# A change to a kernel

A Trainium2 kernel in raw Bass. Each change is traced through the code before it is run; then its result is given, and at the end why.

## The inputs

From the reference program:

~~~python
kernel_name = 'mk_adaln_attn_ffn_d2_seqx_r8_2a09cc'
~~~

The reference program's inputs, by name, type and shape:

~~~text
x: float32 [32, 32, 256]
itok_B_1_198: int32 [32]
itok_B_0_7: int32 [32]
cond_1: float32 [32, 1]
itok_Bx257_0_4111: int32 [32, 257]
itok_B_37_3939: int32 [32]
L0_cond_weights: float32 [200, 32, 32]
L0_attn_ln_g: float32 [256]
L0_attn_ln_b: float32 [256]
L0_attn_Wq: float32 [256, 256]
L0_attn_bq: float32 [256]
L0_attn_Wk: float32 [256, 256]
L0_attn_bk: float32 [256]
L0_attn_Wv: float32 [256, 256]
L0_attn_bv: float32 [256]
L0_attn_Wo: float32 [256, 256]
L0_attn_bo: float32 [256]
L0_cond2_Wg: float32 [256, 1024]
L0_cond2_Wu: float32 [256, 1024]
L0_cond2_Wd: float32 [1024, 256]
L0_cond2_Ag: float32 [8, 256, 16]
L0_cond2_Bg: float32 [8, 16, 1024]
L0_cond2_Au: float32 [8, 256, 16]
L0_cond2_Bu: float32 [8, 16, 1024]
L0_cond2_Ad: float32 [8, 1024, 16]
L0_cond2_Bd: float32 [8, 16, 256]
L0_ffn_w_gate: float32 [1024, 256]
L0_ffn_w_up: float32 [1024, 256]
L0_ffn_w_down: float32 [256, 1024]
L1_cond_Wq: float32 [256, 256]
L1_cond_Wk: float32 [256, 256]
L1_cond_Wv: float32 [256, 256]
L1_cond_Wo: float32 [256, 256]
L1_attn_Wq: float32 [256, 256]
L1_attn_Wk: float32 [256, 256]
L1_attn_Wv: float32 [256, 256]
L1_attn_Wo: float32 [256, 256]
L1_attn_bank_weights: float32 [16, 4]
L1_attn_memories: float32 [4, 16, 16, 16]
L1_attn_memory_norms: float32 [4, 16, 16]
L1_cond2_Wq: float32 [256, 256]
L1_cond2_Wk: float32 [128, 256]
L1_cond2_Wv: float32 [128, 256]
L1_cond2_Wo: float32 [256, 256]
L1_cond2_q_norm_scale: float32 [32]
L1_cond2_k_norm_scale: float32 [32]
L1_cond2_k_blocks: float32 [4112, 4, 16, 32]
L1_cond2_v_blocks: float32 [4112, 4, 16, 32]
L1_ffn_Wr: float32 [16, 256]
L1_ffn_bias: float32 [16]
L1_ffn_Wg: float32 [16, 256, 128]
L1_ffn_Wu: float32 [16, 256, 128]
L1_ffn_Wd: float32 [16, 128, 256]
L1_ffn_sWg: float32 [256, 128]
L1_ffn_sWu: float32 [256, 128]
L1_ffn_sWd: float32 [128, 256]
~~~

## The kernel

This version passes the check below. Parts that the changes do not touch are left out, as marked.

~~~python
import itertools
from contextlib import ExitStack
import numpy as np
import concourse.bass as bass
from concourse import mybir
F32 = mybir.dt.float32
F32R = mybir.dt.float32r
I32 = mybir.dt.int32
U32 = mybir.dt.uint32
ALU = mybir.AluOpType
ACT = mybir.ActivationFunctionType
AXX = mybir.AxisListType.X
P = 128
B, S, D = 32, 32, 256
T = B * S
KC = D // P
NT = T // P
HALF = T // 2
NH, HD = 16, 16
HID = 1024
# ... lines 21 to 160 left out
def program(nc, small_at, x_tok_d, x_feat_d, mix_table, small_d, ints_d, wA_d, wB_d, wF_d, wG_d, wL_d, wP_d,
            cache, wR_d, wE_d, out):
    new_kv = nc.dram_tensor("new_kv", [T, 2 * P], F32).ap()
# ... lines 164 to 166 left out
    with ExitStack() as ctx:
        sems = {}
        def sem(name):
            if name not in sems:
                sems[name] = ctx.enter_context(nc.semaphore(name))
            return sems[name]
# ... lines 173 to 176 left out
        xT = sb("xT", KC * T)[:, :].rearrange("p (c t) -> p c t", c=KC)
        wbig = sb("wbig", wF_d.shape[1] + wG_d.shape[1])
        wbig_at = nc.sbuf_base - 4 * wbig.shape[1]
# ... lines 180 to 183 left out
        work = sb("work", 22016)
# ... lines 185 to 187 left out
        ps = ctx.enter_context(nc.psum_tensor("ps", [P, 8, 512], F32))
# ... lines 189 to 191 left out
        def cut(t, at, n):
            return t[:, at:at + n]
# ... lines 194 to 229 left out
        new_row = small_buf(NGT)
        new_rowi = int_buf(NGT)
        thr = small_buf(NT)
        coef = small_buf(1)
        rms = small_buf(NT * 12)
        ang = small_buf(NT * 16)
        angk = small_buf(NT * 16)
        angc = small_buf(NT * 16)
        tokpos = small_buf(NT)
        def split_buf(name, base, at, cols):
            return nc.alloc_sbuf_tensor_at(name, [P, cols], F32R, offset=base + 4 * at)[:, :]
        n_int = ints_d.shape[1] - NT - 1 - 2 * NT
        token_id = ints[:, n_int:n_int + 2 * NT]
        no_token = ints[:, n_int + 2 * NT:n_int + 2 * NT + 1]
        blank = cut(wmid, 5504, ROW)
        xs = split_buf("x_split", work_at, 13312, 4096).rearrange("p (s c t) -> p s c t", s=2, c=KC)
        gus = split_buf("gate_up_split", work_at, 17408, 3072).rearrange("p (r s m n) -> p r s m n", r=2, s=2, m=6)
        dns = split_buf("down_split", work_at, 20480, 1536).rearrange("p (r s n) -> p r s n", r=2, s=2)
# ... lines 248 to 254 stand in the diff
        zs = [split_buf(name, work_at, at, 2048).rearrange("p (m t) -> p m t", m=2)
              for name, at in (("z_hi", 6656), ("z_lo", 0))]
        zdown = cut(work, 8704, 512)
        zmid = [hid[:, 0, :], hid[:, 1, :], hid[:, 2, :], zdown]
        ATT_TOTAL = dict(k_done=4, q_done=4, v_done=4, k_kept=16, q_kept=8, v_kept=8, scores_done=4, scaled=NT,
                         max_done=NT, shifted=NT, exp_done=NT, sum_done=NT, rec_done=NT, normed=NT, turned=NT, placed=3 * NT,
                         placed_last=NT, pv_done=NT, o_kept=NT, proj_done=4, out=4)
        K_BANK, V_BANK, Q_BANK_ATT = 4, 5, 6
        O_BANK = (7, 5, 7, 4, 0, 1, 0, 1)
        class Attention:
            def __init__(self, inp, w_at, in_ready, load, biased, out_to):
                self.inp, self.in_ready, self.load, self.biased, self.out_to = inp, in_ready, load, biased, out_to
                w = cut(wmid, w_at, 2048).rearrange("p (m c o) -> p m c o", m=4, c=KC)
                self.wq, self.wk, self.wv, self.wo = [w[:, m] for m in range(4)]
                self.k_ops, self.q_ops = (2 * KC, KC) if biased else (2, 1)
                self.second_input = None
                self.beside_tensor = self.beside_vector = self.beside_scalar = None
            def s(self, name):
                return sem("att_" + name)
            def wait(self, engine, name, count):
                engine.wait_ge(self.s(name), count + (0 if self.biased else ATT_TOTAL[name]))
            def tensor(self, pe):
                s, inp = self.s, self.inp
                def project(w, q, bank, done):
                    for c in range(KC):
                        for k in range(KC):
                            mm = nc.tensor.matmul(ps[:, bank, c * D:(c + 1) * D], w[:, k, c * P:(c + 1) * P],
                                                  inp[:, k, q * D:(q + 1) * D], start=(k == 0), stop=(k == KC - 1))
# ... lines 283 to 291 left out
                def value_rows(q):
                    if q:
                        self.wait(pe, "v_kept", 2 * q)
                    for g in (2 * q, 2 * q + 1):
                        for k in range(KC):
                            mm = nc.tensor.matmul(ps[:, V_BANK, (g % 2) * D:(g % 2 + 1) * D],
                                                  inp[:, k, g * P:(g + 1) * P], self.wv[:, k, :],
# ... lines 299 to 328 left out
                def out_rows(n, c):
# ... lines 330 to 332 left out
                    for k in range(KC):
                        mm = nc.tensor.matmul(ps[:, 2 + c, :], self.wo[:, k, c * P:(c + 1) * P],
                                              attT[:, k, n * HALF:(n + 1) * HALF], start=(k == 0), stop=(k == KC - 1))
# ... lines 336 to 383 left out
            def vector(self, dve):
# ... lines 385 to 424 left out
                def keep_projection(n):
                    for c in range(KC):
                        self.wait(dve, "proj_done", 2 * n + c + 1)
                        to = self.out_to[:, c, n * HALF:(n + 1) * HALF]
# ... lines 429 to 458 left out
            def scalar(self, act):
# ... lines 460 to 487 left out
                def place(g):
# ... lines 489 to 491 left out
                    for j in range(3):
                        q = slice(32 * j, 32 * j + 32)
                        nc.scalar.activation(pdiag[q, g % 2, :, q], scor[q, g % 4, :].rearrange("p (h k) -> p h k", h=NH),
                                             ACT.Copy).then_inc(s("placed"), 1)
                def keep_output(g):
                    self.wait(act, "pv_done", g + 1)
                    nc.scalar.activation(attT[:, :, g * P:(g + 1) * P],
                                         ps[:, O_BANK[g], 0:D].rearrange("p (c t) -> p c t", c=KC),
                                         ACT.Copy).then_inc(s("o_kept"), 1)
# ... lines 501 to 544 left out
                    q = slice(96, 128)
                    self.wait(pool, "turned", g + 1)
                    self.wait(pool, "normed", min(g + 2, NT))
                    if g >= 2:
                        self.wait(pool, "pv_done", g - 1)
                    nc.gpsimd.tensor_copy(pdiag[q, g % 2, :, q],
                                          scor[q, g % 4, :].rearrange("p (h k) -> p h k", h=NH)).then_inc(s("placed_last"), 1)
                for g in range(NT + 2):
                    if g >= 3:
                        self.wait(pool, "placed_last", g - 2)
                    if g < NT and g not in (4, 6):
                        shift(g)
                    if 1 <= g <= NT:
                        normalize(g - 1)
                    if g >= 2:
                        place_last(g - 2)
                    if g in (4, 6):
                        self.wait(pool, "placed_last", g - 1)
                        shift(g)
# ... lines 564 to 570 stand in the diff
                self.add, self.out_to = add, out_to
# ... lines 572 to 577 stand in the diff
                if lora:
                    self.units = [(n, p) for n in range(2) for p in range(nj)]
                    self.splits = [j for n in range(2) for j in self.blocks]
                else:
                    self.units = [(n, p) for p in range(nj) for n in range(2)]
                    self.splits = self.blocks
                self.n_units, self.n_splits = len(self.units), len(self.splits)
                self.dn_cols = D + P if lora else D
                self.gu_chunks = 2 * KC + 2 if lora else 2 * KC
            def s(self, name):
                return sem("ffn_" + name)
            def count(self, name, n):
                for layer in self.earlier:
                    n += (4 if name in ("out", "x_hi", "x_lo") else
                          layer.n_splits if name in ("gu_hi", "gu_lo", "dn_hi", "dn_lo") else
                          0 if name in ("z_done", "z_ready", "z_hi", "z_lo", "zd_ready", "sum_done") else layer.n_units)
                return n
            def wait(self, engine, name, n):
                engine.wait_ge(self.s(name), self.count(name, n))
# ... lines 597 to 600 left out
            def tensor(self, pe):
                s, inp = self.s, self.inp
                pe.wait_ge(sem(self.load), 48 if self.lora else 16)
                if self.lora:
                    for n in range(2):
                        pe.wait_ge(sem(self.in_ready[0]), self.in_ready[1] + 2 * n + 2)
                        for m in range(2):
                            for k in range(KC):
                                mm = nc.tensor.matmul(ps[:, (0, 6)[n] + m, :], self.lora["first"][m][:, k, :],
                                                      inp[:, k, n * HALF:(n + 1) * HALF], start=(k == 0), stop=(k == KC - 1))
                            mm.then_inc(s("z_done"), 1)
                def gate_up(i):
# ... lines 613 to 620 left out
                    for m in range(2):
                        o = ps[:, 4 + 2 * (i % 2) + m, :]
                        for k in range(KC):
                            for a, b in THREE:
                                mm = nc.tensor.matmul(o, self.gus[:, w % 2, a, 2 * m + k, :], self.xs[:, b, k, n * HALF:(n + 1) * HALF],
                                                      start=(k == 0 and a == b), stop=(k == KC - 1 and a == 1 and not self.lora))
                        if self.lora:
                            self.wait(pe, "z_lo", 2 * n + 2)
                            for a, b in THREE:
                                mm = nc.tensor.matmul(o, self.gus[:, w % 2, a, 2 * KC + m, :], zs[b][:, m, n * HALF:(n + 1) * HALF],
# ... lines 631 to 652 left out
                    self.wait(pe, "zd_ready", n + 1)
                    for oc in range(KC):
                        mm = nc.tensor.matmul(self.acc(n, oc), self.lora["down_second"][:, oc * P:(oc + 1) * P],
                                              zdown[:, :], start=False, stop=True)
                    mm.then_inc(s("sum_done"), 1)
                for i in range(self.n_units):
                    gate_up(i)
                    if self.extra_tensor:
                        self.extra_tensor(pe, i)
                    if self.lora and i == self.nj + 1:
                        adapters(0)
                    if i >= 1:
                        down(i - 1)
                down(self.n_units - 1)
                if self.lora:
                    adapters(1)
            def x_split_vector(self, dve, n):
                s = self.s
# ... lines 671 to 683 stand in the diff
                    self.wait(dve, "sum_done", n + 1)
                else:
                    self.wait(dve, "down_done", self.n_units - 1 + n)
                for oc in range(KC):
                    to = self.out_to[:, oc, n * HALF:(n + 1) * HALF]
                    if self.add:
                        nc.vector.tensor_tensor(to, self.acc(n, oc), to, ALU.add).then_inc(s("out"), 1)
                    else:
                        nc.vector.tensor_copy(to, self.acc(n, oc)).then_inc(s("out"), 1)
            def keep_adapters(self, dve, n):
                s = self.s
                self.wait(dve, "down_done", self.nj * (n + 1))
                nc.vector.tensor_tensor(zdown[:, :].rearrange("p (b t) -> p b t", t=S),
                                        ps[:, 2, :].rearrange("p (b t) -> p b t", t=S),
                                        admask[:, 16 * n:16 * n + 16].unsqueeze(2).to_broadcast([P, 16, S]),
                                        ALU.mult).then_inc(s("zd_ready"), 1)
            def vector(self, dve):
                s = self.s
                for n in range(2):
                    if n >= self.early:
                        self.x_split_vector(dve, n)
                    if self.lora:
# ... lines 706 to 712 left out
                        for m in range(2):
                            self.wait(dve, "z_hi", 2 * n + m + 1)
                            hi = zs[0][:, m, n * HALF:(n + 1) * HALF]
                            nc.vector.tensor_tensor(zs[1][:, m, n * HALF:(n + 1) * HALF], zmid[2 * n + m], hi.bitcast(F32),
# ... lines 717 to 737 left out
                self.keep_sums(dve, 1)
            def split_gate_up(self, act, k):
                s, j = self.s, self.splits[k]
                if k >= 2:
                    self.wait(act, "up_done", k - 1 if self.lora else 2 * k - 2)
                nc.scalar.activation(self.gus[:, k % 2, 0, 0:self.gu_chunks], self.gate_up[:, :, j * P:(j + 1) * P], ACT.Copy)\
                    .then_inc(s("gu_hi"), 1)
            def split_down(self, act, k):
                s, j = self.s, self.splits[k]
                if k >= 2:
                    self.wait(act, "down_done", k - 1 if self.lora else 2 * k - 2)
                nc.scalar.activation(self.dns[:, k % 2, 0, 0:self.dn_cols], self.down[:, j, :], ACT.Copy).then_inc(s("dn_hi"), 1)
            def schedule(self, i):
                if self.lora:
                    gu, dn = i + 2, i + 1
                else:
                    gu, dn = (i // 2 + 1, None) if i % 2 == 0 else (None, i // 2 + 1)
                keep = lambda k: k if k is not None and k < self.n_splits else None
# ... lines 756 to 769 stand in the diff
                    for n, m in itertools.product(range(2), range(2)):
                        self.wait(act, "z_ready", 2 * n + m + 1)
                        nc.scalar.activation(zs[0][:, m, n * HALF:(n + 1) * HALF], zmid[2 * n + m], ACT.Copy)\
                            .then_inc(s("z_hi"), 1)
                for i, (n, p) in enumerate(self.units):
                    self.wait(act, "gate_done", i + 1)
                    if i >= 2:
                        self.wait(act, "h_ready", i - 1)
                    nc.scalar.activation(gated[:, i % 2, :], ps[:, 4 + 2 * (i % 2), :], ACT.Silu).then_inc(s("act_ready"), 1)
                    gu, dn = self.schedule(i)
                    if gu is not None:
                        self.split_gate_up(act, gu)
                    self.wait(act, "h_ready", i + 1)
                    if i >= 2:
                        self.wait(act, "down_done", i - 1)
                    nc.scalar.activation(hs[:, i % 2, 0, :], hid[:, i % 3, :], ACT.Copy).then_inc(s("h_hi"), 1)
                    if dn is not None:
                        self.split_down(act, dn)
                    if self.following and i == self.nj + 2:
                        self.following.x_split_scalar(act, 0)
                    if self.extra_scalar:
                        self.extra_scalar(act, i)
            def lo_gate_up(self, pool, k):
                s, j = self.s, self.splits[k]
# ... lines 794 to 796 left out
            def lo_down(self, pool, k):
                s, j = self.s, self.splits[k]
# ... lines 799 to 952 left out
        sigq = [cut(t, a + i * HALF, HALF) for t, a in ((work, 0), (work, 19456), (work, 6144), (wbig, NGT * 256)) for i in range(4)]
# ... lines 954 to 957 left out
        share = cut(work, 10240, HALF).rearrange("p (n t) -> p n t", n=2)
        QT = HALF // 2
# ... lines 960 to 966 left out
        def lin_query(pe, n, c):
# ... lines 968 to 972 left out
            for k in range(KC):
                mm = nc.tensor.matmul(ps[:, Q_BANK[n][c], :], lin_wq[:, k, c * P:(c + 1) * P],
                                      yT[:, k, n * HALF:(n + 1) * HALF], start=(k == 0), stop=(k == KC - 1))
            mm.then_inc(sem("lin_q"), 1)
        def lin_tensor(pe):
            def norm(n):
                pe.wait_ge(sem("lin_sig"), 2 * n + 2)
                for c in range(KC):
                    for q in range(2):
                        t0 = n * HALF + q * QT
# ... lines 983 to 985 left out
            def repeat(n, k):
# ... lines 987 to 993 left out
                nc.tensor.matmul(ps[:, REP_BANK[k % 3], :], const("token")[q, :], sig[q, c, n * HALF:(n + 1) * HALF],
# ... lines 995 to 1017 left out
            def project(n):
                for c in range(KC):
                    for k in range(KC):
                        pe.wait_ge(sem("lin_comb"), 2 * n + k + 1)
                        mm = nc.tensor.matmul(ps[:, PROJ_BANK[n][c], :], lin_wo[:, k, c * P:(c + 1) * P],
                                              comb[:, k, n * HALF:(n + 1) * HALF], start=(k == 0), stop=(k == KC - 1))
# ... lines 1024 to 1062 left out
        def lin_sigma(dve, n, c):
            dve.wait_ge(sem("lin_exp"), 2 * n + c + 1)
            nc.vector.scalar_tensor_tensor(sig[:, c, n * HALF:(n + 1) * HALF], ps[:, Q_BANK[n][c], :], 0.0,
# ... lines 1066 to 1076 left out
        def lin_vector(dve):
# ... lines 1078 to 1085 left out
            def scaled(u):
# ... lines 1087 to 1091 left out
                nc.vector.tensor_tensor(sigq[u].rearrange("p (q t) -> p q t", q=2), ps[:, b:b + 2, u % 2 * QT:(u % 2 + 1) * QT],
                                        sig4[:, 4 * c + r, n * HALF:(n + 1) * HALF].rearrange("p (q t) -> p q t", q=2),
                                        ALU.mult).then_inc(sem("lin_scaled"), 1)
            def keep_projection(n):
                for c in range(KC):
                    dve.wait_ge(sem("lin_proj"), 2 * n + c + 1)
                    to = xT[:, c, n * HALF:(n + 1) * HALF]
# ... lines 1099 to 1120 left out
        def lin_scalar(act):
            def keep_repeat(n, k):
                act.wait_ge(sem("lin_repeated"), 8 * n + k + 1)
                nc.scalar.activation(sig4[:, k, n * HALF:(n + 1) * HALF], ps[:, REP_BANK[k % 3], :], ACT.Copy)\
# ... lines 1125 to 1130 left out
            def keep_memories(n):
                for c in range(KC):
                    act.wait_ge(sem("lin_mem"), 2 * n + c + 1)
                    nc.scalar.activation(comb[:, c, n * HALF:(n + 1) * HALF], ps[:, MEM_BANK[n][c], :],
                                         ACT.Copy).then_inc(sem("lin_comb"), 1)
# ... lines 1136 to 1148 left out
        newkv = cut(work, 8192, 2048).rearrange("p (g f) -> p g f", g=NT)
        kTs = [cut(work, a, 640).rearrange("p (b j) -> p b j", b=4) for a in (10240, 8192)]
        kv = cut(wbig, 0, NGT * 256).rearrange("p (i f) -> p i f", i=NGT)
        raw_k = cut(wmid, 5120, 1024).rearrange("p (g k f) -> p g k f", g=NT, k=GRP)
        sqr_k = cut(wmid, 1024, 1024).rearrange("p (g k f) -> p g k f", g=NT, k=GRP)
        qtok = cut(wmid, 3072, 2048).rearrange("p (g f) -> p g f", g=NT)
        raw_q = cut(work, 0, 2048).rearrange("p (g k f) -> p g k f", g=NT, k=8)
        sqr_q = cut(work, 2048, 2048).rearrange("p (g k f) -> p g k f", g=NT, k=8)
        turns_q = cut(work, 4096, 2048).rearrange("p (m g k f) -> p m g k f", m=4, g=4, k=8)
        turns_k = cut(work, 6144, 1024).rearrange("p (m g k f) -> p m g k f", m=4, g=4, k=GRP)
        tables = cut(wmid, 0, 1024).rearrange("p (u m g f) -> p u m g f", u=2, m=4, g=NT)
        pT = cut(wmid, 0, 1024).rearrange("p (b a q) -> p b a q", b=4, a=2)
        plast = cut(wmid, 1024, 256).rearrange("p (a b j) -> p a b j", a=2, b=4)
        plastT = cut(wmid, 1280, 512).rearrange("p (r a q) -> p r a q", r=2, a=2)
        vlast = cut(wmid, 1792, 1024).rearrange("p (r b f) -> p r b f", r=2, b=4)
        pex = cut(wmid, 5120, 960).rearrange("p (r a j) -> p r a j", r=3, a=2)
        page_free = MOE_COLS + wP_d.shape[1]
        masks = split_buf("masks", wbig_at, page_free, B // 4 * NKEY).rearrange("p (q j) -> p q j", q=B // 4)
        token_r = split_buf("token_rows", wbig_at, page_free + B // 4 * NKEY, P)
# ... lines 1168 to 1174 stand in the diff
        LOGIT_BANK = 6
        gsc = small_buf(KC * PHD).rearrange("p (a f) -> p a f", a=2)
        KIND = dict(q=(0, 8, raw_q, sqr_q, turns_q), k=(1, GRP, raw_k, sqr_k, turns_k))
        KV_AT, Q_AT = 0, 4
        def half_of(name, n):
            u, heads, raw, sqr, turns = KIND[name]
            g = slice(4 * n, 4 * n + 4)
            ms = rms[:, 0:64] if name == "q" else rms[:, 64:96]
            ms = ms.rearrange("p (g k) -> p g k", g=NT)[:, g, :]
            if name == "q":
                o = qtok[:, g, :].rearrange("p g (k f) -> p g k f", k=8)
            else:
                o = newkv[:, g, 0:P].rearrange("p g (k f) -> p g k f", k=GRP)
            return heads, raw[:, g], sqr[:, g], turns, ms, o, tables[:, u, :, g, :]
        def make_tables(dve):
            nc.vector.tensor_scalar(gsc[:, 0, :], const("qscale"), 1.0, None, ALU.add).then_inc(sem("page_table"), 1)
            nc.vector.tensor_scalar(gsc[:, 1, :], const("kscale"), 1.0, None, ALU.add).then_inc(sem("page_table"), 1)
            dve.wait_ge(sem("page_table"), 2)
# ... lines 1193 to 1201 left out
        def rotate(dve, name, n):
# ... lines 1203 to 1222 left out
            tt(o, o, ms.unsqueeze(3).to_broadcast([P, 4, heads, PHD]), ALU.mult).then_inc(sem("page_rot"), 1)
        def page_tensor(pe):
            pe.wait_ge(sem("ld_wP"), 16)
            for at, cols in ((KV_AT, slice(2 * P, 4 * P)), (Q_AT, slice(0, 2 * P))):
                for g in range(NT):
                    if at == KV_AT and g % 4 == 0:
                        pe.wait_ge(sem("lin_out"), 2 + g // 2)
                    for k in range(KC):
                        mm = nc.tensor.matmul(ps[:, at + g // 2, (g % 2) * D:(g % 2 + 1) * D], xT[:, k, g * P:(g + 1) * P],
# ... lines 1232 to 1235 left out
            for c in range(KC):
                for k in range(KC):
                    tr = nc.tensor.transpose(ps[:, 4, c * D + k * P:c * D + (k + 1) * P], page_wo[:, k, c * P:(c + 1) * P], ident)
# ... lines 1239 to 1245 left out
            for n in range(2):
                pe.wait_ge(sem("page_rot"), n + 3)
                pe.wait_ge(sem("page_v_raw"), 2)
# ... lines 1249 to 1289 left out
            def values(q4):
# ... lines 1291 to 1307 left out
                mm.then_inc(sem("page_pv"), 1)
            def logits(q4):
                pe.wait_ge(sem("page_o"), q4 + 1)
                for k in range(KC):
                    mm = nc.tensor.matmul(ps[:, LOGIT_BANK, D + q4 * NE:D + (q4 + 1) * NE], oT[:, k, q4 * P:(q4 + 1) * P],
                                          page_wo[:, k, D:D + NE], start=(k == 0), stop=(k == KC - 1))
# ... lines 1314 to 1331 left out
        def page_vector(dve):
# ... lines 1333 to 1356 left out
            def keep(b):
                dve.wait_ge(sem("page_turned"), b + 1)
                if b % 4 == 0 and b:
                    dve.wait_ge(sem("page_pv"), b // 4)
# ... lines 1361 to 1369 left out
        def page_scalar(act):
            def copies(name, n, bank, off):
# ... lines 1372 to 1374 left out
                nc.scalar.activation(raw.rearrange("p g k f -> p g (k f)"), got[:, :, 0:heads * PHD],
                                     ACT.Copy).then_inc(sem("page_raw"), 1)
# ... lines 1377 to 1379 left out
                if name == "k":
                    nc.scalar.activation(newkv[:, 4 * n:4 * n + 4, P:2 * P], got[:, :, P:2 * P],
                                         ACT.Copy).then_inc(sem("page_v_raw"), 1)
# ... lines 1383 to 1396 left out
            nc.scalar.activation(wo_turned.rearrange("p c k -> p (c k)"), ps[:, 4, :], ACT.Copy).then_inc(sem("fold_kept"), 1)
            act.wait_ge(sem("fold_done"), 1)
            nc.scalar.activation(page_wo[:, :, D:D + NE], ps[:, 5, 0:KC * NE].rearrange("p (k e) -> p k e", k=KC), ACT.Copy)\
                .then_inc(sem("fold_kept"), 1)
            root("q", 1)
            act.wait_ge(sem("page_rot"), 4)
            for n in range(2):
                act.wait_ge(sem("page_qt"), 2 * n + 2)
                for g in range(GRP):
                    nc.scalar.activation(qmask[:, 16 * n:16 * n + 16, g, 1, :],
                                         ps[:, 2 + n, :].rearrange("p (b t) -> p b t", t=S), ACT.Copy,
                                         scale=const("quad16")[:, g:g + 1]).then_inc(sem("page_qm"), 1)
            def keep_last(q4):
                act.wait_ge(sem("page_lturned"), q4 + 1)
                if q4 >= 2:
                    act.wait_ge(sem("page_pv"), q4 - 1)
                nc.scalar.activation(plastT[:, q4 % 2], ps[:, 6, 0:2 * P].rearrange("p (a q) -> p a q", a=2),
                                     ACT.Copy).then_inc(sem("page_lT"), 1)
            def keep_output(q4):
                act.wait_ge(sem("page_pv"), q4 + 1)
                nc.scalar.activation(oT[:, :, q4 * P:(q4 + 1) * P].rearrange("p h (b t) -> p b h t", b=4),
                                     ps[:, 7, 0:256].rearrange("p (b h t) -> p b h t", b=4, h=2),
                                     ACT.Copy).then_inc(sem("page_o"), 1)
            def keep_keys(q4):
                kT = kTs[q4 % 2]
                act.wait_ge(sem("page_k"), q4 + 1)
                if q4 == 1:
                    act.wait_ge(sem("page_new"), 32)
                if q4 >= 2:
                    act.wait_ge(sem("page_scores"), 4 * q4 - 4)
                nc.scalar.activation(kT[:, :, 0:P], ps[:, 0, :].rearrange("p (b j) -> p b j", b=4), ACT.Copy)\
                    .then_inc(sem("page_kT"), 1)
                nc.scalar.activation(kT[:, :, P:NKEY], ps[:, 1, 0:P].rearrange("p (b j) -> p b j", b=4), ACT.Copy)\
                    .then_inc(sem("page_kT"), 1)
            keep_keys(0)
            for b in range(B):
                act.wait_ge(sem("page_max"), b + 1)
                if b >= 3:
                    act.wait_ge(sem("page_turned"), b - 2)
                    act.wait_ge(sem("page_norm"), 2 * b - 4)
                for a in range(2):
                    nc.scalar.activation(pex[:, b % 3, a, :], ps[:, 2 + b % 2, a * NKEY:(a + 1) * NKEY], ACT.Exp,
                                         bias=pst[:, b, a:a + 1], accum_out=pst[:, b, 2 + a:3 + a])\
                        .then_inc(sem("page_exp"), 1)
                if b % 4 == 0 and b:
                    keep_last(b // 4 - 1)
                if b % 4 == 2 and b // 4 + 1 < B // 4:
# ... lines 1444 to 1449 stand in the diff
        r0 = 2048
        logit = cut(work, r0, P).rearrange("p (g e) -> p g e", g=NT)
        prb = cut(work, r0 + 128, P).rearrange("p (g e) -> p g e", g=NT)
        wgt = cut(work, r0 + 256, P).rearrange("p (g e) -> p g e", g=NT)
        oh = cut(work, r0 + 384, P).rearrange("p (g e) -> p g e", g=NT)
        best = cut(work, r0 + 512, 64).rearrange("p (g x) -> p g x", g=NT)
        bidx = cut(work, r0 + 576, 64).rearrange("p (g x) -> p g x", g=NT)
        rst = cut(work, r0 + 640, 64).rearrange("p (g x) -> p g x", g=NT)
        bidxu = int_buf(64).rearrange("p (g x) -> p g x", g=NT)
        def after(n, t=work, top=[r0 + 704]):
            top[0] += n
            return cut(t, top[0] - n, n)
        both, place, own = [after(P).rearrange("p (g e) -> p g e", g=NT) for _ in range(3)]
        before = after(P)
        placef = after(2 * NT).rearrange("p (c g) -> p c g", c=2)
        ebase, dbase, n128, tiles, ahead, delta = [after(NE) for _ in range(6)]
        placei = int_buf(2 * NT).rearrange("p (c g) -> p c g", c=2)
        over_w = int_buf(NOVER)
# ... lines 1468 to 1481 left out
        ROW_BANK, WO_BANK = (4, 5, 7, LOGIT_BANK), ((0, 1), (3, 2))
# ... lines 1483 to 1489 left out
        def route_tensor(pe):
            def rows(g):
# ... lines 1492 to 1494 left out
                for k in range(KC):
                    mm = nc.tensor.matmul(ps[:, b, (g % 2) * D:(g % 2 + 1) * D], oT[:, k, g * P:(g + 1) * P], page_wo[:, k, 0:D],
# ... lines 1497 to 1516 left out
            for n in range(2):
                for c in range(KC):
                    if WO_BANK[n][c] == 2:
                        pe.wait_ge(sem("route_place"), 2)
                    for k in range(KC):
                        mm = nc.tensor.matmul(ps[:, WO_BANK[n][c], :], page_wo[:, k, c * P:(c + 1) * P],
                                              oT[:, k, n * HALF:(n + 1) * HALF], start=(k == 0), stop=(k == KC - 1))
                    mm.then_inc(sem("page_wo"), 1)
            pe.wait_ge(sem("rows_kept"), 8)
        def route_vector(dve):
# ... lines 1527 to 1572 left out
            link(nc.vector.reciprocal(rst[:, :, 4], rst[:, :, 3]))
            for c in range(2):
                step_done(tt(rows_of[c][:, :, D], rst[:, :, c], rst[:, :, 4], ALU.mult))
            dve.wait_ge(sem("route_rank"), 1)
            rank = ps[:, 2, P:2 * P].rearrange("p (g e) -> p g e", g=NT)
            over_experts = lambda a: a.unsqueeze(1).to_broadcast([P, NT, NE])
            step_done(ts(own, rank, float(P), None, ALU.is_ge))
            step_done(tt(place, rank, over_experts(ebase), ALU.add))
            link(ts(n128, ps[:, 2, 2 * P:2 * P + NE], 1.0 / P, None, ALU.mult))
            link(tt(steps7, n128.unsqueeze(2).to_broadcast([P, NE, 7]), e16[:, 1:8].unsqueeze(1).to_broadcast([P, NE, 7]),
                    ALU.is_gt))
            link(nc.vector.tensor_reduce(tiles, steps7, AXX, ALU.add))
            link(tt(pairs_lt, pairs_lt, tiles.unsqueeze(1).to_broadcast([P, NE, NE]), ALU.mult))
            link(nc.vector.tensor_reduce(ahead, pairs_lt, AXX, ALU.add))
            link(nc.vector.scalar_tensor_tensor(delta, ahead, float(P), dbase, ALU.mult, ALU.add))
            link(tt(own, own, over_experts(delta), ALU.mult))
            link(tt(place, place, own, ALU.add))
            for c, pick in enumerate((oh, wgt)):
                link(tt(own, place, pick, ALU.mult))
# ... lines 1592 to 1601 stand in the diff
            def link(ins):
                ins.then_inc(sem("route_step"), 1)
                step[0] += 1
                dve.wait_ge(sem("route_step"), step[0])
            by_tile = lambda a: a.unsqueeze(1).to_broadcast([P, NOVER, NE])
            number = const("e16")[:, 0:NOVER].unsqueeze(2).to_broadcast([P, NOVER, NE])
            link(tt(upto, ahead, tiles, ALU.add))
            link(tt(over_oh, by_tile(ahead), number, ALU.is_le))
            link(tt(over_b, by_tile(upto), number, ALU.is_le))
            link(tt(over_oh, over_oh, over_b, ALU.subtract))
            link(tt(over_t, over_oh, by_tile(const("e16")), ALU.mult))
            link(nc.vector.tensor_reduce(jw, over_t, AXX, ALU.add))
            link(ts(jw, jw, float(P), const("slot_at"), ALU.mult, ALU.add))
            nc.vector.tensor_copy(over_w, jw).then_inc(sem("route_place"), 1)
        def tile_x(t):
            return x_tile[:, t, :]
        def tile_w(t):
            return w_low[:, t, :] if t < LOW else w_high[:, t - LOW, :] if t < NE else w_over[t - NE]
        def experts_tensor(pe):
# ... lines 1621 to 1644 left out
            pe.wait_ge(sem("ffn_h_ready"), moe.count("h_ready", 2))
            pe.wait_ge(sem("ffn_out"), moe.count("out", 4))
# ... lines 1647 to 1661 left out
        def experts_vector(dve):
# ... lines 1663 to 1678 left out
            for q in range(5):
# ... lines 1680 to 1683 left out
                if q >= 1:
                    h = q - 1
                    dve.wait_ge(sem("chosen_turned"), h + 1)
                    to = xT[:, :, h * D:(h + 1) * D]
                    nc.vector.tensor_tensor(to, ps[:, 2 * h:2 * h + 2, 0:D], to, ALU.add).then_inc(sem("ffn_out"), 1)
        def experts_scalar(act):
            for t in range(N_TILE + 1):
# ... lines 1691 to 1695 left out
                if t >= 1:
# ... lines 1697 to 1702 left out
                    nc.scalar.activation(y_tile[:, u % 8, :], ps[:, 4 + u % 2, 0:D], ACT.Copy, scale=tile_x(u)[:, D:D + 1])\
# ... lines 1704 to 1718 left out
        def route_scalar(act):
# ... lines 1720 to 1722 left out
            for b in range(4):
                act.wait_ge(sem("rows_made"), b + 1)
                for c in range(2):
                    nc.scalar.activation(rows_of[c][:, 2 * b:2 * b + 2, 0:D],
                                         ps[:, ROW_BANK[b], :].rearrange("p (g f) -> p g f", g=2), ACT.Copy)\
                        .then_inc(sem("rows_kept"), 1)
        att_a = Attention(xnT, 0, ("mix_out", 0), ("ld_wA", 16), True, xT)
        att_b = Attention(xT, 2048, ("ffn_out", 4), ("ld_late", 48), False, yT)
# ... lines 1731 to 1742 left out
        wguE, wdE = [shared[:, a:a + n * w].rearrange("p (k n) -> p k n", k=n) for a, n, w in ((0, 2 * KC, P), (2 * D, 1, D))]
# ... lines 1744 to 1760 left out
            if i != 15:
                return
            act.wait_ge(sem("prep_step"), N_PREP)
            nc.scalar.activation(sinb.rearrange("p g f -> p (g f)"), ang[:, :], ACT.Sin).then_inc(sem("rope_ready"), 1)
            nc.scalar.activation(cosb.rearrange("p g f -> p (g f)"), angc[:, :], ACT.Sin).then_inc(sem("rope_ready"), 1)
            lin_coef_scalar(act)
        def gather(dst, table, rows, bound=None):
            return nc.gpsimd.indirect_dma_start(
                dst, None, table, bass.IndirectOffsetOnAxis(ap=rows.bitcast(U32), axis=0),
                **({} if bound is None else {"bounds_check": bound, "oob_is_err": False}))
        def cached_rows(pool, i):
            if i == 0:
                pool.wait_ge(sem("ffn_z_done"), 4)
                pool.wait_ge(sem("prep_step"), N_SPREAD + 3)
            for t in range(i * B // UNITS, (i + 1) * B // UNITS):
                gather(kv[:, t, :], cache, key_rowi[:, t:t + 1]).then_inc(sem("cached"), 16)
        ffn_a = Gated([], xT, wguA, wdA, HID // P, ("att_out", 0), "ld_wF", ("att_pv_done", NT), ("att_pv_done", NT),
                      lora=lora, out_to=yT, extra_tensor=prep_tensor, extra_vector=prep_vector(0))
# ... lines 1779 to 1786 stand in the diff
            sp.dma_start(ints[:, :], ints_d).then_inc(sem("ld_ints"), 16)
            sp.dma_start(x_tok.rearrange("p g f -> p (g f)"), x_tok_d).then_inc(sem("ld_x_tok"), 16)
            sp.dma_start(small[:, 0:n_early], small_d[:, 0:n_early]).then_inc(sem("ld_early"), 16)
            for pair in range(NT // 2):
                sp.wait_ge(sem(f"mix_gather{pair}"), 32)
                if pair == 1:
                    sp.dma_start(wmid[:, 0:2048], wA_d).then_inc(sem("ld_wA"), 16)
            sp.dma_start(small[:, n_early:], small_d[:, n_early:]).then_inc(sem("ld_small"), 16)
            sp.dma_start(xT.rearrange("p c t -> p (c t)"), x_feat_d).then_inc(sem("ld_x_feat"), 16)
            n = wF_d.shape[1]
            pieces = 3
            cuts = [n * i // pieces for i in range(pieces + 1)]
            for i in range(pieces):
                sp.wait_ge(sem("att_scores_done"), i + 1)
                sp.dma_start(wbig[:, cuts[i]:cuts[i + 1]], wF_d[:, cuts[i]:cuts[i + 1]]).then_inc(sem("ld_wF"), 16)
            sp.wait_ge(sem("att_scores_done"), 4)
            sp.dma_start(wbig[:, n:n + wG_d.shape[1]], wG_d).then_inc(sem("ld_wG"), 16)
            sp.dma_start(wmid[:, 2048:4096], wB_d).then_inc(sem("ld_late"), 16)
            sp.dma_start(wmid[:, 4096:4096 + wL_d.shape[1]], wL_d).then_inc(sem("ld_late"), 16)
            sp.dma_start(wrt[:, :], wR_d).then_inc(sem("ld_late"), 16)
            sp.wait_ge(sem("att_out"), ATT_TOTAL["out"])
            sp.dma_start(sorted_d.rearrange("(t p) f -> p t f", p=P),
# ... lines 1809 to 1824 stand in the diff
                sp.dma_start(x_tile[:, t, :], sorted_d.rearrange("(t p) f -> p t f", p=P)[:, t, :]).then_inc(sem(f"x_read{n}"), 16)
            sp.wait_ge(sem("route_place"), 3)
            sp.wait_ge(sem("ffn_out"), moe.count("out", 4))
            for j in range(NOVER):
                if j >= 3:
                    sp.wait_ge(sem(f"w_over{j % 3}"), 16 * (j // 3))
                row = nc.sync.value_load(over_w[0:1, j:j + 1], min_val=0, max_val=NE * P)
                sp.dma_start(w_over[j], wE_d[bass.ds(row, P), :]).then_inc(sem(f"w_over{j % 3}"), 16)
            sp.wait_ge(sem("y_sent0"), 16 * 16)
            sp.wait_ge(sem("y_sent1"), 16 * 15)
            for q in range(4):
                for c in range(2):
                    sp.dma_start(chosen[:, 2 * q:2 * q + 2, c, :],
                                 chosen_d.rearrange("(c g p) f -> c p g f", c=2, p=P)[c, :, 2 * q:2 * q + 2])\
                        .then_inc(sem(f"chosen{q}"), 16)
            for q in range(4):
                sp.wait_ge(sem("ffn_out"), moe.count("out", 4 + q + 1))
                sp.dma_start(out.rearrange("(c p) t -> p c t", p=P)[:, :, q * D:(q + 1) * D],
                             xT[:, :, q * D:(q + 1) * D]).then_inc(sem("stored"), 16)
            sp.wait_ge(sem("stored"), 64)
        @block.gpsimd
        def _(pool):
# ... lines 1847 to 1850 left out
            ffn_a.gpsimd(pool)
            ffn_b.gpsimd(pool)
            pool.wait_ge(sem("ffn_down_done"), ffn_b.count("down_done", 16))
# ... lines 1854 to 1860 left out
            pool.wait_ge(sem("page_new"), 32)
            def last_values(q4):
# ... lines 1863 to 1865 left out
                if q4 >= 2:
                    pool.wait_ge(sem("page_pv"), q4 - 1)
# ... lines 1868 to 1870 left out
            pool.wait_ge(sem("page_rot"), 2)
            for n, t in enumerate(order):
# ... lines 1873 to 1875 left out
                gather(kv[:, t, :], new_kv, new_rowi[:, t:t + 1], T - 1).then_inc(sem(f"overlay{q4 % 4}"), 16)
# ... lines 1877 to 1880 left out
            moe.gpsimd(pool)
            experts_gpsimd(pool)
        @block.scalar
        def _(act):
            act.wait_ge(sem("masks"), 1)
            z = zeros.unsqueeze(1).to_broadcast([P, 8, 512])
            nc.scalar.activation(vpar.rearrange("p g a h d -> p g (a h d)"), z, ACT.Copy).then_inc(sem("zeroed"), 1)
            nc.scalar.activation(pdiag.rearrange("p r h q -> p (r h q)").rearrange("p (k x) -> p k x", k=8), z, ACT.Copy)\
# ... lines 1889 to 1894 left out
            ffn_a.scalar(act)
            ffn_b.scalar(act)
            act.wait_ge(sem("ffn_down_done"), ffn_b.count("down_done", 16))
# ... lines 1898 to 1901 left out
            moe.scalar(act)
            experts_scalar(act)
        @block.vector
        def _(dve):
# ... lines 1906 to 1933 left out
            def mix_affine(h):
                for c in range(KC):
                    dve.wait_ge(sem("mix_turned"), 2 * h + c + 1)
                    nc.vector.tensor_scalar(xnT[:, c, h * HALF:(h + 1) * HALF], ps[:, 4 + 2 * c + h, :],
# ... lines 1938 to 1949 left out
            ffn_a.vector(dve)
            ffn_b.vector(dve)
# ... lines 1952 to 1956 left out
            moe.vector(dve)
# ... lines 1958 to 1960 left out
        def _(pe):
# ... lines 1962 to 1984 left out
            ffn_a.tensor(pe)
            ffn_b.tensor(pe)
# ... lines 1987 to 1990 left out
            moe.tensor(pe)
# ... lines 1992 to 2006 left out
~~~

## The check

Each version is built for the chip and then run in the instruction-level simulator with its race detector on. The run must end, and the outputs must be finite and agree with the reference within bounds. A version can fail by a data race, a semaphore race, a deadlock, NaN or inf, wrong values, a read of memory that it has not written, or a refusal by the build. The simulator fills memory that was never written with NaN and refuses most reads of bytes that still belong to an earlier tile.

## Change 1, to the kernel above

~~~diff
--- before.py
+++ after.py
@@ -248,7 +248,7 @@
         hs = split_buf("hidden_split", wmid_at, 0, 2048).rearrange("p (r s t) -> p r s t", r=2, s=2)
         xs_e = split_buf("x_split_shared", wbig_at, 0, 4096).rearrange("p (s c t) -> p s c t", s=2, c=KC)
         gus_e = split_buf("gate_up_split_shared", wbig_at, 4096, 3072).rearrange("p (r s m n) -> p r s m n", r=2, s=2, m=6)
-        dns_e = split_buf("down_split_shared", wbig_at, 8000, 1536).rearrange("p (r s n) -> p r s n", r=2, s=2)
+        dns_e = split_buf("down_split_shared", wbig_at, 5632, 1536).rearrange("p (r s n) -> p r s n", r=2, s=2)
         THREE = ((0, 0), (0, 1), (1, 0))
         gated = cut(work, 4096, 1024).rearrange("p (r x) -> p r x", r=2)
         hid = cut(work, 5120, 1536).rearrange("p (r x) -> p r x", r=3)
@@ -564,7 +564,7 @@
         class Gated:
             def __init__(self, earlier, inp, gate_up, down, nj, in_ready, load, gu_free, dn_free, lora=None,
                          add=False, out_to=None, extra_tensor=None, extra_vector=None, extra_scalar=None, extra_gpsimd=None,
-                         splits=None):
+                         splits=None, source=None, split_ahead=False):
                 self.earlier, self.inp, self.gate_up, self.down, self.nj = earlier, inp, gate_up, down, nj
                 self.in_ready, self.load, self.lora = in_ready, load, lora
                 self.gu_free, self.dn_free = gu_free, dn_free
@@ -572,6 +572,8 @@
                 self.extra_tensor, self.extra_vector, self.extra_scalar = extra_tensor, extra_vector, extra_scalar
                 self.extra_gpsimd = extra_gpsimd
                 self.xs, self.gus, self.dns = splits or (xs, gus, dns)
+                self.source = source or (lambda n, c: inp[:, c, n * HALF:(n + 1) * HALF])
+                self.split_ahead = split_ahead
                 self.blocks = list(range(nj))
                 self.following = None
                 self.early = 0
@@ -671,13 +673,13 @@
                 h = slice(n * HALF, (n + 1) * HALF)
                 for c in range(KC):
                     self.wait(dve, "x_hi", 2 * n + c + 1)
-                    nc.vector.tensor_tensor(self.xs[:, 1, c, h], self.inp[:, c, h], self.xs[:, 0, c, h].bitcast(F32),
+                    nc.vector.tensor_tensor(self.xs[:, 1, c, h], self.source(n, c), self.xs[:, 0, c, h].bitcast(F32),
                                             ALU.subtract).then_inc(s("x_lo"), 1)
             def x_split_scalar(self, act, n):
                 h = slice(n * HALF, (n + 1) * HALF)
                 for c in range(KC):
                     act.wait_ge(sem(self.in_ready[0]), self.in_ready[1] + 2 * n + c + 1)
-                    nc.scalar.activation(self.xs[:, 0, c, h], self.inp[:, c, h], ACT.Copy).then_inc(self.s("x_hi"), 1)
+                    nc.scalar.activation(self.xs[:, 0, c, h], self.source(n, c), ACT.Copy).then_inc(self.s("x_hi"), 1)
             def keep_sums(self, dve, n):
                 s = self.s
                 if self.lora:
@@ -756,14 +758,17 @@
                 return keep(gu), keep(dn)
             def first_splits(self):
                 return (0, 1) if self.lora else (0,)
-            def scalar(self, act):
-                s = self.s
+            def first_weights(self, act):
                 act.wait_ge(sem(self.load), 48 if self.lora else 16)
                 act.wait_ge(sem(self.gu_free[0]), self.gu_free[1])
                 for k in self.first_splits():
                     self.split_gate_up(act, k)
                 act.wait_ge(sem(self.dn_free[0]), self.dn_free[1])
                 self.split_down(act, 0)
+            def scalar(self, act):
+                s = self.s
+                if not self.split_ahead:
+                    self.first_weights(act)
                 for n in range(self.early, 2):
                     self.x_split_scalar(act, n)
                 if self.lora:
@@ -1168,7 +1173,6 @@
         assert page_free + B // 4 * NKEY + P <= wbig.shape[1]
         pst = small_buf(B * 6).rearrange("p (b x) -> p b x", b=B)
         oT = cut(wmid, 3072, 2048).rearrange("p (h t) -> p h t", h=2)
-        cT = cut(work, 0, 2048).rearrange("p (c t) -> p c t", c=KC)
         page_w = cut(wpage, 0, 1024).rearrange("p (c o) -> p c o", c=KC)
         page_wo = cut(wpage, 1024, KC * (D + NE)).rearrange("p (c o) -> p c o", c=KC)
         wo_turned = cut(wmid, 2048, 512).rearrange("p (c k) -> p c k", c=KC)
@@ -1444,6 +1448,7 @@
                     keep_keys(b // 4 + 1)
                 if b % 4 == 2 and b > 2:
                     keep_output(b // 4 - 1)
+            moe.first_weights(act)
             keep_last(B // 4 - 1)
             keep_output(B // 4 - 1)
         wr = wrt[:, :].rearrange("p (c e) -> p c e", c=KC)
@@ -1592,10 +1597,6 @@
                 link(nc.vector.tensor_reduce(placef[:, c], own, AXX, ALU.add))
                 nc.vector.tensor_copy(placei[:, c], placef[:, c]).then_inc(sem("route_place"), 1)
             state["route_step"] = step[0]
-            for n in range(2):
-                for c in range(KC):
-                    dve.wait_ge(sem("page_wo"), 2 * n + c + 1)
-                    nc.vector.tensor_copy(cT[:, c, n * HALF:(n + 1) * HALF], ps[:, WO_BANK[n][c], :]).then_inc(sem("page_out"), 1)
         def over_vector(dve):
             tt, ts = nc.vector.tensor_tensor, nc.vector.tensor_scalar
             step = [state["route_step"]]
@@ -1779,8 +1780,8 @@
         ffn_b = Gated([ffn_a], yT, wguB, wdB, HID // P, ("ffn_out", 0), "ld_wG", ("ffn_up_done", 15), ("ffn_down_done", 15),
                       add=True, out_to=xT, extra_vector=prep_vector(UNITS), extra_scalar=angles_scalar, extra_gpsimd=cached_rows)
         ffn_a.following, ffn_b.early = ffn_b, 1
-        moe = Gated([ffn_a, ffn_b], cT, wguE, wdE, 1, ("page_out", 0), "ld_wE", ("page_pv", B // 4), ("page_pv", B // 4),
-                    add=True, out_to=xT, splits=(xs_e, gus_e, dns_e))
+        moe = Gated([ffn_a, ffn_b], None, wguE, wdE, 1, ("page_wo", 0), "ld_wE", ("page_pv", B // 4 - 1), ("page_pv", B // 4 - 1),
+                    add=True, out_to=xT, splits=(xs_e, gus_e, dns_e), source=lambda n, c: ps[:, WO_BANK[n][c], :], split_ahead=True)
         block = ctx.enter_context(nc.Block())
         @block.sync
         def _(sp):
@@ -1809,16 +1810,16 @@
                          blank.unsqueeze(1).to_broadcast([P, N_TILE, ROW])).then_inc(sem("sorted_blank"), 16)
             sp.wait_ge(sem("ffn_out"), 8)
             sp.dma_start(wpage, wP_d).then_inc(sem("ld_wP"), 16)
+            for n in range(2):
+                sp.wait_ge(sem("page_rot"), n + 1)
+                sp.wait_ge(sem("page_v_raw"), n + 1)
+                sp.dma_start(new_kv[n * HALF:(n + 1) * HALF, :].rearrange("(g p) f -> p g f", p=P),
+                             newkv[:, 4 * n:4 * n + 4, :]).then_inc(sem("page_new"), 16)
             sp.wait_ge(sem("lin_scaled"), 16)
             sp.wait_ge(sem("lin_mem"), 4)
             by_expert = wE_d.rearrange("(e p) f -> p e f", p=P)
             sp.dma_start(w_high, by_expert[:, LOW:NE + 1, :]).then_inc(sem("ld_wE"), 16)
             sp.dma_start(w_low, by_expert[:, 0:LOW, :]).then_inc(sem("ld_wE_low"), 16)
-            for n in range(2):
-                sp.wait_ge(sem("page_rot"), n + 1)
-                sp.wait_ge(sem("page_v_raw"), n + 1)
-                sp.dma_start(new_kv[n * HALF:(n + 1) * HALF, :].rearrange("(g p) f -> p g f", p=P),
-                             newkv[:, 4 * n:4 * n + 4, :]).then_inc(sem("page_new"), 16)
             sp.wait_ge(sem("sent"), 16 * 2 * NT)
             sp.wait_ge(sem("ffn_up_done"), moe.count("up_done", 2))
             for n, t in enumerate((slice(0, 4), slice(4, NE), slice(NE, N_TILE))):
~~~

### Trace

1. The hunks in order.
 - `dns_e` moves from column 8000 to 5632 of `wbig`.
 - `Gated` gains `source` and `split_ahead`; both x-split routines read `self.source(n, c)`.
 - `first_weights` is cut out of `scalar`.
 - `cT` is dropped.
 - `moe.first_weights(act)` is called in `page_scalar` before the last `keep_last` and `keep_output`.
 - The `cT` copies and `page_out` increments leave `route_vector`.
 - `moe` takes `("page_wo", 0)`, `("page_pv", 7)` twice, and PSUM banks (0, 1), (3, 2) as source.
 - The SP queue stores `new_kv` before it loads `w_high` and `w_low`.

2. Layout of the shared split buffers, in 4-byte columns of `wbig`. `xs_e` is 0 to 4096. `gus_e` is 4096 to 7168, with r stride 2·6·128 = 1536, so r=0 is 4096 to 5632 and r=1 is 5632 to 7168. `dns_e` is now 5632 to 7168, with r stride 2·384 = 768, so r=0 is 5632 to 6400. Does `dns_e` trample `gus_e`? `moe` has `nj` = 1, so `self.splits` is [0] and `n_splits` is 1. `schedule(0)` gives gu = 1, which `keep` turns to None; `schedule(1)` gives dn = 1, also None. Only k=0 is ever split, so only r=0 of each is written, and 5632 is exactly where the used part of `gus_e` stops. No overlap in use.

3. `first_weights` runs while the last page group is still open. `kv` is `cut(wbig, 0, NGT * 256)`, 256 columns a slot. The wait `page_pv` ≥ 7 means groups q4 = 0..6 have their values matmuls complete, and earlier key reads on the in-order TensorE are complete too. Group 7 uses b = 28..31, and if slot b holds request b (as `cached_rows` with t < B suggests) its columns begin at 28·256 = 7168. The written spans 4096 to 5632 and 5632 to 6400 are slots 16 to 24. They lie below 7168. At the old 8000 the buffer would have met slot 31 (7936 to 8192), which explains the move. The values code itself is left out, but the numbers fit.

4. Can the early call deadlock? `page_pv` ≥ 7 was already demanded at b = 30 by `keep_output(6)`, so that wait is free. `ld_wE` ≥ 16 needs SP to pass `page_rot` 2, `page_v_raw` 2, `lin_scaled` 16 and `lin_mem` 4. The first two come from the k rotations and the value copies before the attention loop; the page projections wait `lin_out`, so the linear stage is ahead of them. The printed lines show nothing in that chain that needs `ld_wE`. The waits can all be met.

5. The SP reorder. `newkv` is `work` 8192 to 10240. It is read once both halves are rotated, and ScalarE's `keep_keys(1)` still waits `page_new` ≥ 32 before `kTs[1]` at 8192 is written. That guard is unchanged. The weight loads start only later than before and keep both of their own waits.

6. PSUM as source. ScalarE reads bank 0, 1, 3, 2 after `page_wo` reaches 2n+c+1; four increments by TensorE meet 1, 2, 3, 4. DVE then waits `x_hi` and reads the same bank, with one PSUM operand and one SBUF operand, which is legal. ACT and DVE never share a bank, since DVE's read of a bank follows ACT's and ACT moves on to another. Bank 2 also holds `rank`; its matmul waits `route_place` ≥ 2, which comes after DVE's last use of `rank`.

7. Who overwrites those banks? The gate and up matmuls use banks 4 + 2·(i%2) + m, that is 4 to 7. The `acc` lines are left out. If `acc` is banks 0 to 3, `down(0)` is issued after `gate_up(1)`, whose operand `xs` for n=1 needs all four `x_lo`. The exact wait stands in left-out lines. `inp` = None is touched only under `self.lora` in the printed code, and `out_to` is given. The printed kernel has no further `page_out` wait.

8. The end of life of `dns_e`. Who next writes `wbig` 5632 to 6400? SP runs `sp.wait_ge(sem("sent"), 16 * 2 * NT)`, then `sp.wait_ge(sem("ffn_up_done"), moe.count("up_done", 2))`, then at once `sp.dma_start(x_tile[:, t, :], ...)` for tiles 0..3, 4..15 and 16 to `N_TILE`. The wait on `up_done`, and on nothing from the down projection, says `x_tile` lies over the buffers dead after the up matmuls: `xs_e` and `gus_e`.

9. The size of `x_tile`. `y_sent0` expects 16·16 and `y_sent1` 16·15, so there are 31 tiles. A row holds D = 256 features plus the gate at column D, so ROW is at least 257. 31·257 = 7967 and 31·258 = 7998. The old `dns_e` began at 8000, just past a 31-tile buffer that starts at column 0. The declaration of `x_tile` is left out, but the wait and the size agree on 0 to about 8000.

10. With ROW = 258, columns 5632 to 6400 are tiles 21 to 24, all in `slice(NE, N_TILE)`, the third DMA. On TensorE the issue order is `gate_up(0)`, `gate_up(1)`, `down(0)`, `down(1)`. The second `up_done` fires when `gate_up(1)` ends. `down(0)` and `down(1)` read `dns[:, 0]` afterwards: they need `h_ready`, the ScalarE split of `hid` and its low part first. SP has no wait on `down_done` before the load, and `sent` concerns only the scatters of routed rows. So the DMA write to `dns_e` and the TensorE reads are unordered.

11. Does another edge close it? The three loads follow each other on SP with no wait between them. The `moe` down matmuls do not gate SP until waits that come after these loads. Nothing printed orders `down(1)` before the third DMA. At 8000 this was harmless; at 5632 it is not.

12. Weighing. The early weight split, the PSUM source and the SP reorder come out ordered. The fault met first is the `x_tile` load over the moved `dns_e`, guarded only by `up_done`. The race detector should report it even when the bytes land late. The remaining doubt is the unseen place of `x_tile`. The forecast is a data race.

Verdict before the run: it fails with a data race (chance of passing: 21 in 100).

### Result

The version failed with a data race.

~~~text
RaceCondition: Single-core race (core 0)
WRITE(wbig) without proper synchronization with prior op READ(down_split_shared_55) which is Pool instruction #194, but this WRITE is only synchronized with Pool instructions through #193. The current op is SDMA packets on HWDGE queue of SP (qSPDynamicHW) engines 0,1,2,3,4,5,6,7,8,9,10,11,12,13,14,15 (#21 on engine 0).
Prior Instruction I-870 :  PL TensorTensor wait:S[ffn_dn_hi]>=25 out=[dt.float32r@down_split_shared_55_set+384:[[1536, 128], [1, 256]]] in=[dt.float32@work_set+21760:[[22016, 128], [1, 256]], dt.float32@down_split_shared_55_set:[[1536, 128], [1, 256]]] op=AluOpType.subtract  update:S[ffn_dn_lo]++1
Current Instruction I-102 :  SP DMACopy out=[dt.float32@wbig_set+4128:[[16128, 128], [258, 15], [1, 258]]] in=[dt.float32@sorted_set+528384:[[258, 128], [33024, 15], [1, 258]]] queue=qSPDynamicHW mode=Copy oob_is_err=True cce_op=AluOpType.bypass single_packet=False ant_dge_precooked=True  update:S[x_read2]+=16
~~~

## Trying a fix

Step 10 found it: the `x_read2` load, from column 4128 in 15 rows of 258, crosses `dns_e` at 5632. The reported reader is Pool instruction #194, the low part that raises `ffn_dn_lo`. The third load must wait for both `down_done` increments, which follow that read and TensorE's.

~~~diff
--- before.py
+++ after.py
@@ -1824,4 +1824,6 @@
             sp.wait_ge(sem("ffn_up_done"), moe.count("up_done", 2))
             for n, t in enumerate((slice(0, 4), slice(4, NE), slice(NE, N_TILE))):
+                if n == 2:
+                    sp.wait_ge(sem("ffn_down_done"), moe.count("down_done", 2))
                 sp.dma_start(x_tile[:, t, :], sorted_d.rearrange("(t p) f -> p t f", p=P)[:, t, :]).then_inc(sem(f"x_read{n}"), 16)
             sp.wait_ge(sem("route_place"), 3)
~~~

The down matmuls need both parts of `dns_e`, so their second completion follows the Pool read and the last TensorE read. `keep_sums` already waits for this same count of two, and the shared expert's down projection needs none of the three loads, so no deadlock is expected. The first two loads end at column 4128, below `dns_e`. What remains is a hidden fault in the PSUM source or in left-out lines; that risk looks modest. Chance of passing: 86 in 100.

The patched version passed the check.

The run confirms that the fault is gone under the simulator; the patched version was not run on a chip. The patch cures it: only the third load waits, giving up its overlap with the down projections. "must wait for both `down_done` increments" is too strong: a `dns_e` placed clear of the loads would need no wait. That those projections need none of the three loads was partly a guess at left-out lines.

## Why change 1 failed

Bytes of a reused region must not be rewritten before their last readers are ordered ahead. The rule follows from the code's reuse of `wbig` and from the race report. Before the change the place protected these lines: 31 rows of 258 end at 7998, and `dns_e` began at 8000, so `up_done` was enough for the buffers that the load did cover.

A chip can be harmed (not run): the DMA may replace down weights before they are read. The DMA page of the Trainium skill says that DMA engines do not wait on semaphores: any wait is made by the issuing sequencer before dispatch, and in the failing version no wait there supplied an edge from these readers.

The trace in hindsight. Steps 8 to 11 decided it. The message names Pool's subtract as reader; the trace named the TensorE reads and not that subtract; the low part in its step 10 is that of `hid`. Step 2 is false in "5632 is exactly where the used part of `gus_e` stops": with `gu_chunks` 4 of 6 the used columns end at 4864 + 512 = 5376; only the allocation of r=0 ends at 5632. Step 3 is false in the same way in "The written spans 4096 to 5632 and 5632 to 6400": those are allocations, and the early ScalarE splits write only 4096 to 4608 and 5632 to 5888; both lie below 7168, so its conclusion is not changed. Step 5 is false in "It is read once both halves are rotated": SP stores the first half of `newkv` after `page_rot` 1 and `page_v_raw` 1, and the second after 2; its conclusion stands. Steps 9 and 10 rested on the undeclared place and width of `x_tile`; the result settles both, start column 0 and row 258. Step 3's slot order and step 7's `acc` banks were assumptions from left-out lines; the patched version keeps the early split and the PSUM source, and passed.

To carry over. When a scratch buffer moves inside a shared region, recompute which later writes, by a DMA or an engine, land on its new columns, and check that each is ordered after the buffer's last readers, not just those of its neighbours.
